# A change to a kernel

A Trainium2 kernel in raw Bass for eight cores. Each change is traced through the code before it is run; then its result is given, and at the end why.

## The inputs

From the reference program:

~~~python
kernel_name = 'mk_recurrent_d1_jaxref_2048_cbf732'
def setup_inputs(seed: int = 0):
    np.random.seed(seed)
    _w = jnp.asarray
    def _L0_attn_setup():
        import jax, jax.numpy as jnp
        import numpy as np
        D_MODEL = 2048
        NHEAD = 16
        LN_EPS = 1e-05
        key = jax.random.key(seed)
        ks = jax.random.split(key, 6)
        scale = 1.0 / np.sqrt(D_MODEL)
        return {'x': jax.random.normal(ks[0], (4, 4096, D_MODEL), dtype=jnp.float32), 'Wq': jax.random.normal(ks[1], (D_MODEL, D_MODEL), dtype=jnp.float32) * scale, 'Wv': jax.random.normal(ks[2], (D_MODEL, D_MODEL), dtype=jnp.float32) * scale, 'Wg': jax.random.normal(ks[3], (D_MODEL, D_MODEL), dtype=jnp.float32) * scale, 'Wo': jax.random.normal(ks[4], (D_MODEL, D_MODEL), dtype=jnp.float32) * scale, 'beta': jnp.full((NHEAD,), -0.2, dtype=jnp.float32), 'ln_g': jnp.ones((D_MODEL,), dtype=jnp.float32), 'ln_b': jnp.zeros((D_MODEL,), dtype=jnp.float32)}
    _L0_attn_in = _L0_attn_setup()
    def _L0_ffn_setup():
        import jax, jax.numpy as jnp
        import numpy as np
        DIM = 2048
        INNER = 4 * DIM
        EPS = 1e-05
        def simple_rms_norm(x):
            d = x.shape[-1]
            n = jnp.linalg.norm(x, axis=-1, keepdims=True)
            return x / jnp.maximum(n, 1e-12) * jnp.sqrt(jnp.asarray(d, x.dtype))
        def activation_quant(x):
            scale = 127.0 / jnp.clip(jnp.max(jnp.abs(x), axis=-1, keepdims=True), EPS)
            return jnp.clip(jnp.round(x * scale), -128, 127) / scale
        def weight_quant(w):
            scale = 1.0 / jnp.clip(jnp.mean(jnp.abs(w)), EPS)
            return jnp.clip(jnp.round(w * scale), -1, 1) / scale
        def ste(x, q):
            return x + jax.lax.stop_gradient(q - x)
        def bitlinear158(x, w):
            xn = simple_rms_norm(x)
            xq = ste(xn, activation_quant(xn))
            wq = ste(w, weight_quant(w))
            return jnp.einsum('bsi,oi->bso', xq, wq)
        key = jax.random.key(seed)
        k1, k2, k3 = jax.random.split(key, 3)
        x = jax.random.normal(k1, (4, 2048, DIM), dtype=jnp.float32)
        w1 = jax.random.normal(k2, (INNER, DIM), dtype=jnp.float32) * DIM ** (-0.5)
        w2 = jax.random.normal(k3, (DIM, INNER), dtype=jnp.float32) * INNER ** (-0.5)
        return {'x': x, 'w1': w1, 'w2': w2}
    _L0_ffn_in = _L0_ffn_setup()
    _d = {
        "L0_attn_x": _L0_attn_in["x"],
        "L0_attn_Wq": _L0_attn_in["Wq"],
        "L0_attn_Wv": _L0_attn_in["Wv"],
        "L0_attn_Wg": _L0_attn_in["Wg"],
        "L0_attn_Wo": _L0_attn_in["Wo"],
        "L0_attn_beta": _L0_attn_in["beta"],
        "L0_attn_ln_g": _L0_attn_in["ln_g"],
        "L0_attn_ln_b": _L0_attn_in["ln_b"],
        "L0_ffn_w1": _L0_ffn_in["w1"],
        "L0_ffn_w2": _L0_ffn_in["w2"],
    }
    _x0 = _d["L0_attn_x"]
    _d["L0_attn_x"] = jax.random.normal(jax.random.fold_in(jax.random.key(seed), 1), (2, 16384, 2048), dtype=_x0.dtype)
    del _x0
    return _d
~~~

## The kernel

This version passes the check below. Parts that the changes do not touch are left out, as marked.

~~~python
import numpy as np
import ml_dtypes
import concourse.bass as bass
import concourse.mybir as mybir
from concourse.bass_utils import run_bass_kernel_spmd
from contextlib import ExitStack
F32 = mybir.dt.float32
BF16 = mybir.dt.bfloat16
FP8 = mybir.dt.float8e4
I32 = mybir.dt.int32
AF = mybir.ActivationFunctionType
ALU = mybir.AluOpType
# ... lines 13 to 16 left out
TOK = 4096
# ... lines 18 to 21 left out
SQD = 45.254833995939045
# ... lines 23 to 29 stand in the diff
EARLY_AT = (0, 4, 10)
# ... lines 31 to 33 left out
        self.sem, self.n, self.table = sem, 0, table
    def up(self, *name, k=1):
        self.n += k
        if name:
            self.table[name] = self.n
        return k
    def mark(self, *name):
        self.table[name] = self.n
    def at(self, *name):
        return self.table.get(name, 1)
# ... lines 44 to 50 stand in the diff
    return [ABS_BASE[st] + g for g in share(ABS_SHARE[st], s)]
# ... lines 52 to 55 left out
    return [k for k in range(12, 25) if slot_step(k) == s]
# ... lines 57 to 62 stand in the diff
    return share(QUANT_SHARE[st], s)
def ring_attn(hf, st, c):
    return 64 * hf + 16 * st + c
# ... lines 66 to 83 left out
def quad_tile(qd, t):
    a, pz = divmod(qd, 2)
# ... lines 86 to 108 left out
def _program(nc, tables):
# ... lines 110 to 128 left out
    with ExitStack() as ctx:
        base = (nc.sbuf_base + 63) // 64 * 64
        spot = [0]
        def at(name, width, dtyp, off):
            return nc.alloc_sbuf_tensor_at(name, [128, width], dtyp, offset=base + off)
        OX, OY, ORING, OZ = 0, 65536, 131072, 147456
        OXT, OROW, OMACC, OBG, OQST, OP, OSM = 163840, 172032, 176128, 178176, 194560, 198656, 206848
        xn = at("xn", 32768, BF16, OX)
        y = at("y", 32768, BF16, OY)
        wr = [at(f"wr{i}", 2048, BF16, ORING + 4096 * i) for i in range(4)]
        sumy = at("sumy", 2048, F32, OZ)
        sumq = at("sumq", 2048, F32, OZ + 8192)
        xs = [at(f"xs{i}", 2048, F32, OZ + 8192 * i if i < 2 else OY + 8192 * (i - 2)) for i in range(4)]
        xt = [at(f"xt{i}", 512, F32, OXT + 2048 * i) for i in range(4)]
        xti = [at(f"xti{i}", 512, I32, OXT + 2048 * i) for i in range(4)]
        meanb = at("meanb", 512, F32, OROW)
        rsb = at("rsb", 512, F32, OROW + 2048)
        macc = [at("macc0", 512, F32, OMACC), at("macc1", 512, F32, OP + 4096)]
        bg = [at(f"bg{i}", 1024, F32, OBG + 4096 * i) for i in range(4)]
        bgi = [at(f"bgi{i}", 1024, I32, OBG + 4096 * i) for i in range(4)]
# ... lines 149 to 165 left out
        vt = [at(f"vt{i}", 512, F32, OX + 49152 + 2048 * i) for i in range(2)]
        sg = [at(f"sg{i}", 512, F32, OX + 53248 + 2048 * i) for i in range(2)]
        sin = [at(f"sin{i}", 512, BF16, OX + 57344 + 1024 * i) for i in range(4)]
# ... lines 169 to 175 left out
        sg4 = [at(f"sg4{i}", 512, F32, OX + 53248 + 2048 * i if i < 2 else OQST + 2048 * (i - 2)) for i in range(4)]
# ... lines 177 to 182 left out
        xres = [at(f"xres{i}", 512, F32, OP + 2048 * i) for i in range(4)]
# ... lines 184 to 218 left out
        BASE = [small(f"BASE{i}", 64, BF16) for i in range(2)]
        zsum = small("zsum", 8)
        cons = small("cons", 2)
        wcol = small("wcol", 8)
        fh = small("fh", 32)
        assert OSM + spot[0] <= 212800, spot[0]
        ps = [ctx.enter_context(nc.psum_tensor(f"ps{i}", [128, 512], F32)) for i in range(8)]
        def tally(name):
            return Tally(ctx.enter_context(nc.semaphore(name)), tables.setdefault(name, {}))
        T = tally("t_done")
        V = tally("v_done")
        S = tally("s_done")
# ... lines 231 to 234 left out
        P = tally("p_done")
        PF = [[tally(f"pref_loaded{h}{j}") for j in range(4)] for h in range(5)]
        BG = [tally(f"bg_loaded{i}") for i in range(4)]
# ... lines 238 to 241 left out
        XR = [tally(f"res_loaded{i}") for i in range(4)]
        SI = [tally(f"s_loaded{i}") for i in range(4)]
# ... lines 244 to 246 left out
        def xn_at(c, n):
            return xn[:, 2048 * c + 512 * n:2048 * c + 512 * n + 512]
        def y_at(c, n):
            return y[:, 2048 * c + 512 * n:2048 * c + 512 * n + 512]
        def tok(t, n):
            return t[:, 512 * n:512 * n + 512]
# ... lines 253 to 259 left out
        def unit(dram, blk, u):
            hi, th = QUADRANT[u // 4]
            oc = 8 * hi + 2 * (u % 4)
# ... lines 263 to 284 left out
        def sync(b):
            def load_x(n, m):
                i = 4 * n + m
                if n == 4 and m < 2:
                    b.wait_ge(V.sem, V.at("yg", 0, 63))
                elif i >= 4:
                    b.wait_ge(V.sem, V.at("xst", i - 4 if i < 6 else i - 2))
                r = 512 * n + 128 * m
                k = xs_at(i)
                b.dma_start(out=xs[k][:, :], in_=x_d[r:r + 128, :]).then_inc(XS[k].sem, XS[k].up("x", i, k=16))
# ... lines 295 to 309 stand in the diff
                if g < 4:
                    b.wait_ge(T.sem, T.at("pz", 22))
                elif g < 260:
# ... lines 313 to 315 left out
                b.dma_start(out=bg[g % 4][:, :], in_=bg_src(k)).then_inc(BG[g % 4].sem, BG[g % 4].up("bg", g, k=16))
# ... lines 317 to 337 left out
            for st in (GV, GG, GO):
                for s in range(64):
# ... lines 340 to 353 stand in the diff
                        load_pair(QUANT_BASE[st] + j)
                    if st == GO and s % 2 == 1:
# ... lines 356 to 359 left out
                b.wait_ge(T.sem, T.at("blk", r - 4))
# ... lines 361 to 393 left out
        def pool(b):
# ... lines 395 to 397 left out
                    b.wait_ge(T.sem, T.at("blk", r - 4))
                b.dma_start(out=wr[r % 4][:, :], in_=W_d[st][c]).then_inc(RG[r % 4].sem, RG[r % 4].up("w", r, k=16))
            def load_pref(g):
                old = home_before(g)
                if old >= 0:
                    b.wait_ge(T.sem, T.at("pz", old))
                elif PREF_HOME[g] == 4:
# ... lines 405 to 407 left out
                    b.dma_start(out=t[:, :], in_=xp_d[128 * i:128 * i + 128, :]).then_inc(sem.sem, sem.up("p", i, k=16))
# ... lines 409 to 415 stand in the diff
                if c == 0:
                    b.tensor_copy(tok(sumy, n), y_at(c, n)).then_inc(P.sem, P.up("sumy", hf, s))
                else:
                    b.wait_ge(P.sem, P.at("sumy", hf, s - 4))
                    b.tensor_tensor(tok(sumy, n), tok(sumy, n), y_at(c, n), ALU.add).then_inc(P.sem, P.up("sumy", hf, s))
# ... lines 421 to 424 left out
                    b.wait_ge(P.sem, P.at("sumq", hf, s - 4))
                b.tensor_tensor(tok(sumq, n), tok(sumq, n), sqt[s % 2][:, :], ALU.add).then_inc(P.sem, P.up("sumq", hf, s))
# ... lines 427 to 447 left out
            for k in range(16, 128):
                if k + 3 < 128:
                    load_w((k + 3) // 64, (k + 3) // 16 % 4, (k + 3) % 16)
                hf, st, c = k // 64, k // 16 % 4, k % 16
                if st == GV:
                    for s in range(4 * c, 4 * c + 4):
                        add_sum(hf, s)
# ... lines 455 to 460 stand in the diff
            for i in range(2):
                b.wait_ge(SS[i].sem, SS[i].at("s", 1, 14 + i))
            def load_xq(blk, c):
                i = 128 + 16 * blk + c
                b.wait_ge(V.sem, V.at("xqi", i - 4))
                b.wait_ge(S.sem, S.at("xq", i - 4))
                b.dma_start(out=xt[i % 4][:, :], in_=xT_d[blk, c]).then_inc(XP[i % 4].sem, XP[i % 4].up("xt", i, k=16))
# ... lines 468 to 478 left out
                        b.wait_ge(T.sem, T.at("up", 0, 63))
# ... lines 480 to 488 left out
            def load_units(blk, x):
                for j in range(4):
                    u = 4 * x + j
                    b.wait_ge(OS[j].sem, OS[j].n)
                    b.dma_start(out=two(xres[j][:, :]), in_=unit(xT_d, blk, u)).then_inc(XR[j].sem, XR[j].up("x", blk, u, k=16))
                    hi, th = QUADRANT[x]
                    oc, t0 = 8 * hi + 2 * j, 512 * (blk % 4) + 256 * th
                    b.dma_start(out=two(sin[j][:, :]), in_=s_d[blk // 4, oc:oc + 2, :, t0:t0 + 256].rearrange("o p t -> p o t")
# ... lines 497 to 508 stand in the diff
                b.dma_start(out=unit(out_d, blk, u), in_=two(xres[j][:, :])).then_inc(OS[j].sem, OS[j].up("o", blk, u, k=16))
# ... lines 510 to 518 left out
            for pz in range(4):
                for j in range(4):
                    oc = 4 * pz + j
                    if pz > 0:
                        b.wait_ge(OS[j].sem, OS[j].n)
                    b.dma_start(out=xres[j][:, :], in_=xT_d[0, oc]).then_inc(XR[j].sem, XR[j].up("x", 0, oc, k=16))
                    b.dma_start(out=sin[j][:, :], in_=s_d[0, oc, :, 0:512]).then_inc(SI[j].sem, SI[j].up("s", 0, oc, k=16))
                for qd in QUADS[pz]:
                    for i in range(5):
                        store_combo(qd, i)
# ... lines 529 to 535 stand in the diff
                    if blk == 1:
# ... lines 537 to 549 left out
        def vector(b):
            def own():
                b.wait_ge(V.sem, V.n)
# ... lines 553 to 555 left out
            def x_sub(n, m):
                i = 4 * n + m
                h = xs_at(i)
                b.wait_ge(XS[h].sem, XS[h].at("x", i))
                own()
                for k in range(4):
                    b.bn_stats(bst[:, 6 * k:6 * k + 6], xs[h][:, 512 * k:512 * k + 512]
                               ).then_inc(V.sem, V.up("xst", i))
                own()
                b.bn_aggr(mv[:, 2 * m:2 * m + 2], bst[:, :]).then_inc(V.sem, V.up())
                if m == 3:
                    own()
                    b.tensor_copy(MEAN[:, 4 * n:4 * n + 4], mv[:, 0:8:2]).then_inc(V.sem, V.up())
                    own()
                    b.tensor_copy(VAR[:, 4 * n:4 * n + 4], mv[:, 1:8:2]).then_inc(V.sem, V.up("xvar", n))
            def x_rows(n, banks):
                b.wait_ge(T.sem, T.at("bmean", n))
# ... lines 573 to 579 stand in the diff
            def x_max(n, c):
                i = 16 * n + c
# ... lines 582 to 587 stand in the diff
                    b.tensor_tensor(acc[:, :], acc[:, :], xsq[i % 2][:, :], ALU.max).then_inc(V.sem, V.up("xmax", i))
            def x_chunk(n, c):
                i = 16 * n + c
                t = xt[i % 4]
                b.wait_ge(XT[i % 4].sem, XT[i % 4].at("xt", i))
                own()
# ... lines 594 to 604 stand in the diff
                own()
                b.reciprocal(f[:, 16:24], f[:, 8:16]).then_inc(V.sem, V.up())
                own()
                b.scalar_tensor_tensor(f[:, 16:24], f[:, 0:8], 0.5, f[:, 16:24], ALU.mult, ALU.mult).then_inc(V.sem, V.up())
                own()
                b.scalar_tensor_tensor(f[:, 8:16], f[:, 8:16], 0.5, f[:, 16:24], ALU.mult, ALU.add).then_inc(V.sem, V.up())
            def x_final(n, bank):
                cc = slice(4 * n, 4 * n + 4)
                b.wait_ge(T.sem, T.at("mtr", n))
                own()
                b.reduce_max(fx[:, 0:4], ps[bank][:, :].rearrange("p (m f) -> p m f", m=4), AX.X
                             ).then_inc(V.sem, V.up("xmx", n))
                b.tensor_tensor(fx[:, 4:8], RS[:, cc], RS[:, cc], ALU.mult).then_inc(V.sem, V.up())
                own()
                b.scalar_tensor_tensor(fx[:, 4:8], VAR[:, cc], float(D), fx[:, 4:8], ALU.mult, ALU.mult
                                       ).then_inc(V.sem, V.up())
                own()
                b.tensor_scalar(fx[:, 0:8], fx[:, 0:8], 1e-34, None, ALU.max).then_inc(V.sem, V.up("xn2", n))
                b.wait_ge(S.sem, S.at("xnrm", n))
                refine(fx)
                own()
                b.tensor_scalar(fx[:, 12:16], fx[:, 12:16], 1e-12, None, ALU.max).then_inc(V.sem, V.up())
                own()
                b.reciprocal(fx[:, 16:20], fx[:, 12:16]).then_inc(V.sem, V.up())
                own()
                b.tensor_scalar(fx[:, 16:20], fx[:, 16:20], SQD, None, ALU.mult).then_inc(V.sem, V.up())
                own()
                b.tensor_tensor(fx[:, 20:24], fx[:, 8:12], RS[:, cc], ALU.mult).then_inc(V.sem, V.up())
                own()
                b.tensor_tensor(fx[:, 20:24], fx[:, 20:24], fx[:, 16:20], ALU.mult).then_inc(V.sem, V.up())
                own()
                b.tensor_scalar(fx[:, 20:24], fx[:, 20:24], 1e-5, None, ALU.max).then_inc(V.sem, V.up())
                own()
                b.reciprocal(fx[:, 0:4], fx[:, 20:24]).then_inc(V.sem, V.up())
                b.tensor_scalar(E1[:, cc], fx[:, 20:24], 1.0 / 127.0, None, ALU.mult).then_inc(V.sem, V.up())
                own()
                b.scalar_tensor_tensor(fx[:, 0:4], fx[:, 16:20], 127.0, fx[:, 0:4], ALU.mult, ALU.mult
                                       ).then_inc(V.sem, V.up())
                own()
                b.tensor_tensor(AQ[:, cc], fx[:, 0:4], RS[:, cc], ALU.mult).then_inc(V.sem, V.up("xfin", n))
# ... lines 645 to 697 left out
                b.wait_ge(X.sem, X.at("xt", i))
# ... lines 699 to 701 left out
                b.tensor_tensor(xti[i % 4][:, :], xt[i % 4][:, :], rsb[:, :], ALU.mult).then_inc(V.sem, V.up("xqi", i))
# ... lines 703 to 726 left out
            b.wait_ge(T.sem, T.at("pz", 23))
# ... lines 728 to 740 left out
# ... lines 741 to 753 stand in the diff
            def quant_share(st, s, n=64):
                for j in (quant_steps(st, s) if n == 64 else share(QUANT_SHARE[st], s, n)):
                    quant_pair(QUANT_BASE[st] + j)
            for hf in range(2):
                if hf == 1:
                    b.wait_ge(S.sem, S.at("abs", 255))
                    own()
                    b.reduce_sum(wcol[:, 0:1], absw[:, 0:128], AX.X).then_inc(V.sem, V.up())
                    b.reduce_sum(wcol[:, 1:2], absw[:, 128:256], AX.X).then_inc(V.sem, V.up("wtot"))
                    b.wait_ge(T.sem, T.at("wtot"))
                    own()
# ... lines 765 to 773 stand in the diff
                        quant_share(Q, s)
                for s, (c, n) in enumerate(steps(hf, GV)):
# ... lines 776 to 779 left out
                    b.wait_ge(T.sem, T.at("mm", hf, GV, s))
# ... lines 781 to 798 left out
                b.wait_ge(P.sem, P.at("sumq", hf, 63))
                for n in range(4):
                    own()
                    b.tensor_tensor(nrmt[n % 2][:, :], tok(sumy, n), tok(sumy, n), ALU.mult).then_inc(V.sem, V.up())
                    b.wait_ge(T.sem, T.at("ymsq", hf, n))
                    own()
                    b.scalar_tensor_tensor(tok(sumq, n), ps[4 + n][:, :], 1.0 / D, nrmt[n % 2][:, :],
# ... lines 806 to 812 stand in the diff
                    b.wait_ge(V.sem, V.at("nrm2", hf, s))
                    b.scalar_tensor_tensor(y_at(c1, n1), nrmt[s % 2][:, :], lnb[:, c1:c1 + 1], gate[s % 4][:, :],
                                           ALU.add, ALU.mult).then_inc(V.sem, V.up("yg", hf, s))
                for s, (c, n) in enumerate(steps(hf, GG)):
                    own()
                    b.tensor_tensor(nrmt[s % 2][:, :], y_at(c, n), tok(sumy, n), ALU.subtract
                                    ).then_inc(V.sem, V.up("nrm1", hf, s))
# ... lines 820 to 825 stand in the diff
                        quant_share(GG, s)
# ... lines 827 to 844 stand in the diff
# ... lines 845 to 847 left out
                        quant_share(GO, s)
# ... lines 849 to 852 left out
                b.wait_ge(T.sem, T.at("up", blk, ic))
# ... lines 854 to 859 left out
            def up_stats(blk, ic):
# ... lines 861 to 871 left out
                elif blk > 0:
                    b.tensor_tensor(hsum[p][:, :], hsum[p][:, :], hsq[i % 2][:, :], ALU.add
                                    ).then_inc(V.sem, V.up("acc", blk, ic))
# ... lines 875 to 900 stand in the diff
# ... lines 901 to 919 left out
            def t_ops(blk, p, k0, k1):
                (ha, ta, sign), (hb, tb) = (T_PAIR[p][0] + (T_PAIR[p][2],)), T_PAIR[p][1]
                for kc in range(k0, k1):
# ... lines 923 to 926 left out
                        b.wait_ge(T.sem, T.at("blk", ring_down(blk, 8 * p0 + 2 * a0 + 1)))
                    b.tensor_tensor(t_at(t), h_at(blk, 32 * ha + kc)[:, 256 * ta:256 * ta + 256],
                                    h_at(blk, 32 * hb + kc)[:, 256 * tb:256 * tb + 256],
                                    ALU.add if sign > 0 else ALU.subtract).then_inc(V.sem, V.up("t", blk, p, kc))
            def part(t, i):
                return t[:, 512 * i:512 * i + 512]
# ... lines 933 to 939 stand in the diff
                b.tensor_tensor(two(vt[u % 2][:, :]), two(vt[u % 2][:, :]), e2_half(QUADRANT[u // 4][1]), ALU.mult
# ... lines 941 to 1069 left out
        def scalar(b):
            def own():
                b.wait_ge(S.sem, S.n)
# ... lines 1073 to 1078 left out
            def x_rs(n):
                b.wait_ge(V.sem, V.at("xvar", n))
                own()
                b.activation(lnv[:, :], VAR[:, 4 * n:4 * n + 4], AF.Ln, bias=eps).then_inc(S.sem, S.up())
                own()
                b.activation(RS[:, 4 * n:4 * n + 4], lnv[:, :], AF.Exp, scale=-0.5).then_inc(S.sem, S.up("xrs", n))
            def x_nrm(n):
                b.wait_ge(V.sem, V.at("xn2", n))
                b.activation(fx[:, 8:16], fx[:, 0:8], AF.Sqrt).then_inc(S.sem, S.up("xnrm", n))
            def x_sq(n, c):
                i = 16 * n + c
                b.wait_ge(V.sem, V.at("xc", i))
                if i >= 2:
                    b.wait_ge(V.sem, V.at("xmax", i - 2))
                b.activation(xsq[i % 2][:, :], xt[i % 4][:, :], AF.Square).then_inc(S.sem, S.up("xsq", i))
# ... lines 1094 to 1108 left out
            def pref_base(g):
# ... lines 1110 to 1112 left out
                    b.wait_ge(T.sem, T.at("pz", g - 2))
                for jj in range(4):
                    b.activation(BASE[p][:, 16 * jj:16 * jj + 16], expc[p][:, 16 * jj:16 * jj + 16], AF.Exp,
                                 bias=pbias[p][:, jj:jj + 1]).then_inc(S.sem, S.up("base", g))
# ... lines 1117 to 1123 left out
            def evac(hf, st, s, c, n, bank):
                b.wait_ge(T.sem, T.at("mm", hf, st, s))
                if st == Q:
                    if hf == 1 and s == 0:
                        b.wait_ge(T.sem, T.at("mm", 0, GO, 63))
# ... lines 1129 to 1135 left out
                else:
# ... lines 1137 to 1140 left out
                    b.activation(sst[c % 2][:, 512 * n:512 * n + 512], ps[bank][:, :], AF.Copy
                                 ).then_inc(S.sem, S.up("ev", hf, st, s))
            def absmean(st, s):
                for g in abs_share(st, s):
# ... lines 1145 to 1150 stand in the diff
                for c in range(16):
                    x_sq(n, c)
# ... lines 1153 to 1184 left out
            def q_conv(blk, c):
                i = 128 + 16 * blk + c
                b.wait_ge(V.sem, V.at("xqi", i))
                if blk < 2 and c == 0:
                    b.wait_ge(T.sem, T.at("mm", 1, GG, 63))
                b.activation(xq[blk % 2][:, 512 * c:512 * c + 512], xti[i % 4][:, :], AF.Copy
                             ).then_inc(S.sem, S.up("xq", i))
# ... lines 1192 to 1200 stand in the diff
                        b.wait_ge(P.sem, P.at("sumq", hf, s - 2))
                    if hf == 1 and s < 2:
                        b.wait_ge(SS[1].sem, SS[1].at("s", 0, 15))
                    if c == 0:
                        b.activation(tok(sumq, n), y_at(c, n), AF.Square).then_inc(S.sem, S.up("ysq", hf, s))
                    else:
# ... lines 1207 to 1237 stand in the diff
                i = 64 * blk + ic
# ... lines 1239 to 1255 left out
                    square(blk, ic)
# ... lines 1257 to 1262 stand in the diff
                                q_conv(blk + 1, k)
# ... lines 1264 to 1271 left out
                for n in range(128 if blk else 64):
# ... lines 1273 to 1283 left out
                    else:
                        kc, th = half_of(n)
                        b.activation(h_at(blk, kc)[:, 256 * th:256 * th + 256], qh[n % 4][:, :], AF.Copy
# ... lines 1287 to 1289 left out
                for u in range(16):
# ... lines 1291 to 1303 stand in the diff
            b.wait_ge(V.sem, V.at("init"))
            def spread(bank, src, n):
                for m in range(4):
                    mm = b.matmul(ps[bank][:, 128 * m:128 * m + 128], wide(src[:, 4 * n + m:4 * n + m + 1]), ident[:, :],
                                  start=True, stop=True)
                return mm
            def x_rows(n, banks):
                b.wait_ge(S.sem, S.at("xrs", n))
                if n > 0:
                    b.wait_ge(V.sem, V.at("rsb", n - 1))
                spread(banks[0], MEAN, n).then_inc(T.sem, T.up("bmean", n))
                spread(banks[1], RS, n).then_inc(T.sem, T.up("brs", n))
            def x_maxes(n, bank):
                b.wait_ge(V.sem, V.at("xmax", 16 * n + 15))
                for m in range(4):
                    mm = b.matmul(ps[bank][:, 128 * m:128 * m + 128], macc_of(n)[:, 128 * m:128 * m + 128], ident[:, :],
                                  start=True, stop=True)
                mm.then_inc(T.sem, T.up("mtr", n))
            def pref_group(g):
                b.wait_ge(S.sem, S.at("base", g))
                for jj in range(4):
                    i = 4 * g + jj
                    for k in range(4):
                        mm = b.matmul(ps[4 + k][0:16, :], BASE[g % 2][:, 16 * jj:16 * jj + 16],
# ... lines 1328 to 1337 left out
                mm.then_inc(T.sem, T.up("mm", hf, st, s))
# ... lines 1339 to 1357 left out
                    b.wait_ge(P.sem, P.at("xn", 16 * n + 15))
# ... lines 1359 to 1375 left out
            for dc in range(16):
                mm = b.matmul(ps[7][:, 16 * dc:16 * dc + 16], zb[0:16, 128 * dc:128 * dc + 128], id16[0:16, :],
# ... lines 1378 to 1380 left out
            for hf in range(2):
                if hf == 1:
                    for s, (c, n) in enumerate(steps(1, Q)):
                        if s == 1:
# ... lines 1385 to 1394 stand in the diff
                    if s >= 4:
                        b.wait_ge(V.sem, V.at("scan", hf, s - 4))
                    else:
                        b.wait_ge(S.sem, S.at("ev", hf, Q, 63))
                        b.wait_ge(V.sem, V.at("xmx", 3 if hf == 0 else 7))
                    if hf == 0 and n == 0:
# ... lines 1401 to 1403 left out
                        for dc in range(16):
                            mm = b.matmul(ps[4][:, c:c + 1], wr[r % 4][:, 128 * dc:128 * dc + 128],
                                          zT[:, 16 * dc + c:16 * dc + c + 1], start=(dc == 0), stop=(dc == 15))
                        mm.then_inc(T.sem, T.up("carry", c))
                    project(hf, GV, s, c, n, s % 4)
                for s, (c, n) in enumerate(steps(hf, GG)):
                    if s >= 4:
                        b.wait_ge(S.sem, S.at("ev", hf, GG, s - 4))
# ... lines 1412 to 1435 stand in the diff
                    if c == 0:
                        b.wait_ge(V.sem, V.at("yg", hf, 60 + n))
                    project(hf, GO, s, c, n, s % 4)
            def up(blk, ic):
                r = ring_up(blk, ic // 2)
                bank = up_bank(blk, ic)
                if ic >= EARLY + 4 or 4 <= ic < EARLY:
                    b.wait_ge(V.sem, V.at("u", blk, ic - 4))
                elif ic >= EARLY and blk == 0:
                    b.wait_ge(S.sem, S.at("ev", 1, GO, 60 + ic - EARLY))
                elif ic >= EARLY and blk == 1:
                    b.wait_ge(V.sem, V.at("v", 0, 8 + ic - EARLY))
                elif ic >= EARLY:
                    b.wait_ge(V.sem, V.at("sum", blk - 1, 8 + ic - EARLY))
                elif blk == 0:
                    b.wait_ge(V.sem, V.at("qrow", 1, 2))
                elif blk == 1:
                    b.wait_ge(V.sem, V.at("u", 0, EARLY - 4 + ic))
                elif blk == 2:
                    b.wait_ge(V.sem, V.at("qrow", 2, 2))
                else:
                    b.wait_ge(V.sem, V.at("u", blk - 1, 60 + ic))
                if ic % 2 == 0:
                    b.wait_ge(RF[r % 4].sem, RF[r % 4].at("w", r))
                if ic == 0:
                    b.wait_ge(S.sem, S.at("xq", 128 + 16 * blk + 15))
                for dc in range(16):
                    mm = b.matmul(ps[bank][:, :], wf[r % 4][:, 2048 * (ic % 2) + 128 * dc:2048 * (ic % 2) + 128 * dc + 128],
                                  xq[blk % 2][:, 512 * dc:512 * dc + 512], start=(dc == 0), stop=(dc == 15))
                mm.then_inc(T.sem, T.up("up", blk, ic))
                if ic % 2 == 1:
                    T.mark("blk", r)
# ... lines 1468 to 1503 left out
                        mm.then_inc(T.sem, T.up("blk", r))
# ... lines 1505 to 1556 left out
                            mm.then_inc(T.sem, T.up("blk", r))
# ... lines 1558 to 1594 left out
        xc = np.ascontiguousarray(x[seq, t0:t0 + TOK])
# ... lines 1596 to 1610 left out
~~~

## The check

Each version is built for the chip and then run in the instruction-level simulator with its race detector on. The run must end, and the outputs must be finite and agree with the reference within bounds. A version can fail by a data race, a semaphore race, a deadlock, NaN or inf, wrong values, a read of memory that it has not written, or a refusal by the build. The simulator fills memory that was never written with NaN and refuses most reads of bytes that still belong to an earlier tile.

## Change 1, to the kernel above

~~~diff
--- before.py
+++ after.py
@@ -23,7 +23,7 @@
 SQI = 90.50966799187809
 Q, GV, GG, GO = 0, 1, 2, 3
 ABS_SHARE = {0: 24, 1: 90, 2: 100, 3: 42}
-QUANT_SHARE = {0: 42, 1: 16, 2: 14, 3: 32, 4: 24}
+QUANT_SHARE = {0: 36, 1: 20, 2: 20, 3: 32, 4: 20}
 EARLY = 8
 NE = EARLY // 2
 SPLIT = 5
@@ -44,7 +44,7 @@
 def share(total, s, steps=64):
     return range(total * s // steps, total * (s + 1) // steps)
 ABS_BASE = {0: 0, 1: 24, 2: 114, 3: 214}
-QUANT_BASE = {0: 0, 1: 42, 2: 58, 3: 72, 4: 104}
+QUANT_BASE = {0: 0, 1: 36, 2: 56, 3: 76, 4: 108}
 def abs_share(st, s):
     if st == 0:
         return [ABS_BASE[0] + g for g in share(ABS_SHARE[0], s - 48, 16)] if s >= 48 else []
@@ -57,6 +57,10 @@
 def home_before(g):
     old = [i for i in range(g) if PREF_HOME[i] == PREF_HOME[g]]
     return old[-1] if old else -1
+def o0_step(i):
+    return 5 + i * 58 // 63
+def o0_chunks(s):
+    return [divmod(i + 64, 16) for i in range(64) if o0_step(i) == s]
 def quant_steps(st, s):
     if st == Q:
         return share(QUANT_SHARE[Q], s, 56) if s < 56 else []
@@ -295,15 +299,15 @@
             def load_xt(n, c):
                 i = 16 * n + c
                 if i >= 4:
-                    if i < 68:
-                        b.wait_ge(P.sem, P.at("xn", i - 4))
-                    else:
-                        b.wait_ge(V.sem, V.at("xn", i - 4))
+                    b.wait_ge(P.sem, P.at("xn", i - 4))
                     b.wait_ge(S.sem, S.at("xsq", i - 4))
                 b.dma_start(out=xt[i % 4][:, :], in_=xT_d[n, c]).then_inc(XT[i % 4].sem, XT[i % 4].up("xt", i, k=16))
             def load_xq(blk, c):
                 i = 128 + 16 * blk + c
-                b.wait_ge(V.sem, V.at("xn", i - 4) if i < 132 else V.at("xqi", i - 4))
+                if i < 132:
+                    b.wait_ge(P.sem, P.at("xn", i - 4))
+                else:
+                    b.wait_ge(V.sem, V.at("xqi", i - 4))
                 b.wait_ge(S.sem, S.at("xq", i - 4) if i >= 132 else S.at("xsq", i - 4))
                 b.dma_start(out=xt[i % 4][:, :], in_=xT_d[blk, c]).then_inc(XT[i % 4].sem, XT[i % 4].up("xt", i, k=16))
             def load_bg(g, k):
@@ -340,14 +344,14 @@
                     for g in abs_share(st, s):
                         load_bg(g, g)
                     if st == GO:
-                        n, r = 4 + s // 16, s % 16
                         if s < 4:
                             load_x(4, s)
-                        if n < 7 and r in (8, 10, 12, 14):
-                            load_x(n + 1, (r - 8) // 2)
-                        if r >= 8:
-                            load_xt(n, 2 * (r - 8))
-                            load_xt(n, 2 * (r - 8) + 1)
+                            load_xt(4, s)
+                        for n, c in o0_chunks(s):
+                            if (n, c) < (7, 12):
+                                load_xt(n + (c + 4) // 16, (c + 4) % 16)
+                            if n < 7 and c in (1, 2, 5, 8):
+                                load_x(n + 1, (1, 2, 5, 8).index(c))
             for st in range(4):
                 for s in range(64):
                     for j in quant_steps(st, s):
@@ -409,7 +413,9 @@
             def x_norm(n, c):
                 i = 16 * n + c
                 b.wait_ge(V.sem, V.at("xc", i))
-                b.tensor_tensor(xn_at(c, n), xt[i % 4][:, :], rsb[:, :], ALU.mult).then_inc(P.sem, P.up("xn", i))
+                if n >= 4 and c == 0:
+                    b.wait_ge(T.sem, T.at("mm", 0, GG, 60 + n - 4))
+                b.tensor_tensor(xn_at(c, n % 4), xt[i % 4][:, :], rsb[:, :], ALU.mult).then_inc(P.sem, P.up("xn", i))
             def add_sum(hf, s):
                 c, n = divmod(s, 4)
                 b.wait_ge(V.sem, V.at("y", hf, s))
@@ -455,6 +461,10 @@
                         if c > 0:
                             add_square(hf, s)
                 if st == GO:
+                    if hf == 0:
+                        for s in range(4 * c, 4 * c + 4):
+                            for xnn, xc in o0_chunks(s):
+                                x_norm(xnn, xc)
                     b.wait_ge(S.sem, S.at("ev", hf, GO, 4 * c + 3))
                     b.dma_start(out=s_d[hf, c], in_=sst[c % 2][:, :]
                                 ).then_inc(SS[c % 2].sem, SS[c % 2].up("s", hf, c, k=16))
@@ -497,12 +507,13 @@
                                 ).then_inc(SI[j].sem, SI[j].up("s", blk, u, k=16))
             def finish(blk, u):
                 j = u % 4
+                t = sg4[j if blk else j % 2]
                 b.wait_ge(S.sem, S.at("silu", blk, u))
                 b.wait_ge(SI[j].sem, SI[j].at("s", blk, u))
-                b.tensor_tensor(sg4[j][:, :], sg4[j][:, :], sin[j][:, :], ALU.mult).then_inc(P.sem, P.up("gs", blk, u))
+                b.tensor_tensor(t[:, :], t[:, :], sin[j][:, :], ALU.mult).then_inc(P.sem, P.up("gs", blk, u))
                 b.wait_ge(XR[j].sem, XR[j].at("x", blk, u))
                 b.wait_ge(P.sem, P.at("gs", blk, u))
-                b.tensor_tensor(xres[j][:, :], xres[j][:, :], sg4[j][:, :], ALU.add).then_inc(P.sem, P.up("fin", blk, u))
+                b.tensor_tensor(xres[j][:, :], xres[j][:, :], t[:, :], ALU.add).then_inc(P.sem, P.up("fin", blk, u))
             def store_unit(blk, u):
                 j = u % 4
                 b.wait_ge(P.sem, P.at("fin", blk, u))
@@ -529,7 +540,8 @@
                     load_quad(qd + 1)
                 for j in range(4):
                     oc = 4 * pz + j
-                    b.wait_ge(V.sem, V.at("out", 0, oc))
+                    finish(0, oc)
+                    b.wait_ge(P.sem, P.at("fin", 0, oc))
                     b.dma_start(out=out_d[0, oc], in_=xres[j][:, :]).then_inc(OS[j].sem, OS[j].up("o", 0, oc, k=16))
             for blk in range(1, 8):
                 for ic in range(EARLY, 64):
@@ -573,7 +585,7 @@
                 own()
                 b.tensor_copy(meanb[:, :], ps[banks[0]][:, :]).then_inc(V.sem, V.up("meanb", n))
                 b.wait_ge(T.sem, T.at("brs", n))
-                if 0 < n <= 4:
+                if n > 0:
                     b.wait_ge(P.sem, P.at("xn", 16 * n - 1))
                 own()
                 b.tensor_copy(rsb[:, :], ps[banks[1]][:, :]).then_inc(V.sem, V.up("rsb", n))
@@ -582,6 +594,8 @@
                 b.wait_ge(S.sem, S.at("xsq", i))
                 own()
                 acc = macc_of(n)
+                if c == 0 and n > 4:
+                    b.wait_ge(T.sem, T.at("mtr", n - 1))
                 if c == 0:
                     b.tensor_copy(acc[:, :], xsq[i % 2][:, :]).then_inc(V.sem, V.up("xmax", i))
                 else:
@@ -594,11 +608,6 @@
                 b.tensor_tensor(t[:, :], t[:, :], meanb[:, :], ALU.subtract).then_inc(V.sem, V.up("xc", i))
                 if c > 0:
                     x_max(n, c - 1)
-                if n >= 4:
-                    if c == 0:
-                        b.wait_ge(T.sem, T.at("mm", 0, GG, 60 + n - 4))
-                    b.wait_ge(V.sem, V.at("xc", i))
-                    b.tensor_tensor(xn_at(c, n % 4), t[:, :], rsb[:, :], ALU.mult).then_inc(V.sem, V.up("xn", i))
                 if c == 15:
                     x_max(n, c)
             def refine(f):
@@ -741,13 +750,9 @@
             def quant_pair(j):
                 for hh in range(2):
                     g = 256 + 2 * j + hh
-                    b.wait_ge(BG[g % 4].sem, BG[g % 4].at("bg", g))
-                    col = wcol[:, 4:5] if j < 64 else wcol[:, 5:6]
-                    own()
-                    b.tensor_scalar(bgi[g % 4][:, :], bg[g % 4][:, :], col, None, ALU.mult).then_inc(V.sem, V.up())
+                    b.wait_ge(S.sem, S.at("qs", g))
                     if hh == 0 and j >= 2:
                         b.wait_ge(QS[j % 2].sem, QS[j % 2].at("q", j - 2))
-                    own()
                     b.tensor_scalar(qst[j % 2][:, 1024 * hh:1024 * hh + 1024], bgi[g % 4][:, :], 1.0, -1.0,
                                     ALU.min, ALU.max, saturate=False).then_inc(V.sem, V.up("qf", g))
                 V.mark("quant", j)
@@ -765,9 +770,9 @@
                     b.tensor_scalar(wcol[:, 2:4], ps[4][:, 0:2], 1.0 / (INNER * D), 1e-5, ALU.mult, ALU.max
                                     ).then_inc(V.sem, V.up("wmean"))
                     own()
-                    b.reciprocal(wcol[:, 4:6], wcol[:, 2:4]).then_inc(V.sem, V.up())
+                    b.reciprocal(wcol[:, 4:6], wcol[:, 2:4]).then_inc(V.sem, V.up("wscale"))
                     for s in range(64):
-                        if s == 4:
+                        if s == 0:
                             x_final(7, 5)
                             own()
                             b.tensor_scalar(E1[:, :], E1[:, :], wcol[:, 2:3], None, ALU.mult).then_inc(V.sem, V.up("e1"))
@@ -806,7 +811,6 @@
                                            ALU.mult, ALU.subtract).then_inc(V.sem, V.up())
                     own()
                     b.tensor_scalar(tok(sumq, n), tok(sumq, n), 0.0, None, ALU.max).then_inc(V.sem, V.up("yvar", hf, n))
-                b.wait_ge(S.sem, S.at("yrs", hf))
                 def gated(s):
                     c1, n1 = divmod(s, 4)
                     b.wait_ge(S.sem, S.at("ev", hf, GG, s))
@@ -820,6 +824,8 @@
                     if s > 0:
                         gated(s - 1)
                     b.wait_ge(V.sem, V.at("nrm1", hf, s))
+                    if s < 4:
+                        b.wait_ge(S.sem, S.at("yrs", hf, s))
                     b.scalar_tensor_tensor(nrmt[s % 2][:, :], nrmt[s % 2][:, :], lng[:, c:c + 1], tok(sumq, n),
                                            ALU.mult, ALU.mult).then_inc(V.sem, V.up("nrm2", hf, s))
                     if hf == 1:
@@ -827,18 +833,16 @@
                 gated(63)
                 for s in range(64):
                     if hf == 0:
-                        n, r = 4 + s // 16, s % 16
                         if s < 4:
                             x_sub(4, s)
-                        if r == 3 and n > 4:
-                            x_final(n - 1, 5)
-                        if r == 7:
-                            x_rows(n, (6, 7))
-                        if r >= 8:
-                            x_chunk(n, 2 * (r - 8))
-                            x_chunk(n, 2 * (r - 8) + 1)
-                        if n < 7 and r in (9, 11, 13, 15):
-                            x_sub(n + 1, (r - 9) // 2)
+                        for n, c in o0_chunks(s):
+                            if c == 0:
+                                x_rows(n, (6, 7))
+                            x_chunk(n, c)
+                            if n > 4 and c == 3:
+                                x_final(n - 1, 5)
+                            if n < 7 and c in (1, 4, 7, 10):
+                                x_sub(n + 1, (1, 4, 7, 10).index(c))
                     else:
                         if s in (3, 36):
                             q_rows(s // 32, (5, 6, 7))
@@ -875,26 +879,13 @@
             def down_evac(blk, pz):
                 def scale(j):
                     b.wait_ge(T.sem, T.at("down", blk, pz))
+                    if 4 * pz + j >= 2:
+                        b.wait_ge(S.sem, S.at("silu", blk, 4 * pz + j - 2))
                     own()
                     b.tensor_tensor(vt[j % 2][:, :], ps[4 * (pz % 2) + j][:, :], e2b[:, :], ALU.mult
                                     ).then_inc(V.sem, V.up("v", blk, 4 * pz + j))
-                def finish(j):
-                    oc = 4 * pz + j
-                    b.wait_ge(S.sem, S.at("silu", blk, oc))
-                    b.wait_ge(SI[j].sem, SI[j].at("s", blk, oc))
-                    b.tensor_tensor(sg[j % 2][:, :], sg[j % 2][:, :], sin[j][:, :], ALU.mult).then_inc(V.sem, V.up())
-                    b.wait_ge(XR[j].sem, XR[j].at("x", blk, oc))
-                    own()
-                    b.tensor_tensor(xres[j][:, :], xres[j][:, :], sg[j % 2][:, :], ALU.add
-                                    ).then_inc(V.sem, V.up("out", blk, oc))
-                scale(0)
-                scale(1)
-                finish(0)
-                scale(2)
-                finish(1)
-                scale(3)
-                finish(2)
-                finish(3)
+                for j in range(4):
+                    scale(j)
             def combo(qd, piece):
                 i, q = divmod(piece, 4)
                 k = (5 * qd + i) % 4
@@ -933,7 +924,7 @@
             def out_unit(blk, u, x, y):
                 if u >= 2:
                     b.wait_ge(S.sem, S.at("silu", blk, u - 2))
-                elif blk > 1:
+                else:
                     b.wait_ge(S.sem, S.at("silu", blk - 1, 14 + u))
                 b.tensor_tensor(vt[u % 2][:, :], x, y, ALU.add).then_inc(V.sem, V.up("sum", blk, u))
                 b.wait_ge(V.sem, V.at("sum", blk, u))
@@ -1145,6 +1136,15 @@
                     b.wait_ge(BG[g % 4].sem, BG[g % 4].at("bg", g))
                     b.activation(bg[g % 4][:, :], bg[g % 4][:, :], AF.Abs, accum_out=absw[:, g:g + 1]
                                  ).then_inc(S.sem, S.up("abs", g))
+            def quant_scale(st, s, n=64):
+                for j in (quant_steps(st, s) if n == 64 else share(QUANT_SHARE[st], s, n)):
+                    j += QUANT_BASE[st]
+                    for g in (256 + 2 * j, 257 + 2 * j):
+                        b.wait_ge(BG[g % 4].sem, BG[g % 4].at("bg", g))
+                        if g == 256:
+                            b.wait_ge(V.sem, V.at("wscale"))
+                        b.activation(bgi[g % 4][:, :], bg[g % 4][:, :], AF.Copy,
+                                     scale=wcol[:, 4:5] if j < 64 else wcol[:, 5:6]).then_inc(S.sem, S.up("qs", g))
             order = q0_steps()
             x_rs(0)
             for n in range(4):
@@ -1192,9 +1192,11 @@
             for hf in range(2):
                 if hf == 1:
                     for s, (c, n) in enumerate(steps(1, Q)):
-                        if s == 4:
+                        if s == 2:
                             x_nrm(7)
                         evac(1, Q, s, c, n, s % 4)
+                        if s >= 2:
+                            quant_scale(Q, s - 2)
                 for s, (c, n) in enumerate(steps(hf, GV)):
                     b.wait_ge(V.sem, V.at("y", hf, s))
                     if s >= 6:
@@ -1207,31 +1209,37 @@
                         b.activation(sqt[s % 2][:, :], y_at(c, n), AF.Square).then_inc(S.sem, S.up("ysq", hf, s))
                     if hf == 0:
                         absmean(GV, s)
+                    else:
+                        quant_scale(GV, s)
                 for s, (c, n) in enumerate(steps(hf, GG)):
                     evac(hf, GG, s, c, n, s % 4)
                     if s == 3:
-                        b.wait_ge(V.sem, V.at("yvar", hf, 3))
-                        b.activation(sumq[:, :], sumq[:, :], AF.Ln, bias=eps).then_inc(S.sem, S.up())
-                        own()
-                        b.activation(sumq[:, :], sumq[:, :], AF.Exp, scale=-0.5).then_inc(S.sem, S.up("yrs", hf))
+                        for k in range(4):
+                            b.wait_ge(V.sem, V.at("yvar", hf, k))
+                            b.activation(tok(sumq, k), tok(sumq, k), AF.Ln, bias=eps).then_inc(S.sem, S.up())
+                            own()
+                            b.activation(tok(sumq, k), tok(sumq, k), AF.Exp, scale=-0.5).then_inc(S.sem, S.up("yrs", hf, k))
                     if hf == 0:
                         absmean(GG, s)
+                    else:
+                        quant_scale(GG, s)
                 for s, (c, n) in enumerate(steps(hf, GO)):
-                    if hf == 0:
-                        xnn, r = 4 + s // 16, s % 16
-                        if r == 3 and xnn > 4:
-                            x_nrm(xnn - 1)
-                        if r == 5:
-                            x_rs(xnn)
-                        if r >= 8:
-                            x_sq(xnn, 2 * (r - 8))
-                            x_sq(xnn, 2 * (r - 8) + 1)
                     evac(hf, GO, s, c, n, s % 4)
                     if hf == 0:
+                        if s == 4:
+                            x_rs(4)
+                        for xnn, xc in o0_chunks(s):
+                            x_sq(xnn, xc)
+                            if xnn > 4 and xc == 3:
+                                x_nrm(xnn - 1)
+                            if xnn < 7 and xc == 11:
+                                x_rs(xnn + 1)
                         absmean(GO, s)
-                    elif s % 2 == 1 and s > 3:
-                        k = (s - 5) // 2
-                        q_conv(k // 16, k % 16)
+                    else:
+                        if s % 2 == 1 and s > 3:
+                            k = (s - 5) // 2
+                            q_conv(k // 16, k % 16)
+                        quant_scale(GO, s)
             for k in (30, 31):
                 q_conv(1, k % 16)
             def square(blk, ic):
@@ -1257,6 +1265,8 @@
             for blk in range(8):
                 for ic in range(EARLY if blk else 0, 64):
                     up_act(blk, ic)
+                    if blk == 0 and ic % 2 == 1:
+                        quant_scale(4, ic // 2, 32)
                     if 1 <= blk < 7:
                         for k in range(16):
                             if q_step(blk, k) == ic:
@@ -1291,13 +1301,13 @@
                     b.wait_ge(V.sem, V.at("v", blk, u))
                     if blk == 0:
                         if u >= 2:
-                            b.wait_ge(V.sem, V.at("out", 0, u - 2))
+                            b.wait_ge(P.sem, P.at("fin", 0, u - 2))
                         b.activation(sg[u % 2][:, :], vt[u % 2][:, :], AF.Silu).then_inc(S.sem, S.up("silu", 0, u))
                     else:
                         if u >= 4:
                             b.wait_ge(P.sem, P.at("fin", blk, u - 4))
-                        elif blk > 1:
-                            b.wait_ge(P.sem, P.at("fin", blk - 1, 12 + u))
+                        else:
+                            b.wait_ge(P.sem, P.at("fin", blk - 1, 12 + u if blk > 1 else 15))
                         b.activation(sg4[u % 4][:, :], vt[u % 2][:, :], AF.Silu).then_inc(S.sem, S.up("silu", blk, u))
         def tensor(b):
             b.wait_ge(CL.sem, CL.at("all"))
@@ -1385,10 +1395,9 @@
                             b.wait_ge(V.sem, V.at("wtot"))
                             b.matmul(ps[4][:, 0:2], ones[:, :], wcol[:, 0:2], start=True, stop=True
                                      ).then_inc(T.sem, T.up("wtot"))
-                        if s == 3:
                             x_maxes(7, 5)
                         b.wait_ge(S.sem, S.at("ev", 1, Q, s - 4) if s >= 4 else S.at("ev", 0, GO, 60 + s))
-                        b.wait_ge(V.sem, V.at("xn", 16 * (4 + n) + 15))
+                        b.wait_ge(P.sem, P.at("xn", 16 * (4 + n) + 15))
                         project(1, Q, s, c, n, s % 4)
                 for s, (c, n) in enumerate(steps(hf, GV)):
                     r = ring_attn(hf, GV, c)
@@ -1412,24 +1421,26 @@
                     else:
                         b.wait_ge(V.sem, V.at("scan", hf, 60 + s))
                     project(hf, GG, s, c, n, s % 4)
-                    if s == 3:
-                        b.wait_ge(P.sem, P.at("sumy", hf, 63))
+                    if s == 2:
                         for k in range(4):
+                            b.wait_ge(P.sem, P.at("sumy", hf, 60 + k))
                             b.matmul(ps[4 + k][:, :], ones[:, :], tok(sumy, k), start=True, stop=True
                                      ).then_inc(T.sem, T.up("ymean", hf, k))
-                    if s == 4:
-                        b.wait_ge(P.sem, P.at("sumq", hf, 63))
+                    if s == 3:
                         for k in range(4):
+                            b.wait_ge(P.sem, P.at("sumq", hf, 60 + k))
                             b.wait_ge(V.sem, V.at("ymean", hf, k))
                             b.matmul(ps[4 + k][:, :], ones[:, :], tok(sumq, k), start=True, stop=True
                                      ).then_inc(T.sem, T.up("ymsq", hf, k))
                 for s, (c, n) in enumerate(steps(hf, GO)):
                     if hf == 0:
-                        xnn, r = 4 + s // 16, s % 16
-                        if r == 2 and xnn > 4:
-                            x_maxes(xnn - 1, 5)
-                        if r == 7:
-                            x_rows(xnn, (6, 7))
+                        if s == 5:
+                            x_rows(4, (6, 7))
+                        for xnn, xc in o0_chunks(s):
+                            if xnn > 4 and xc == 0:
+                                x_maxes(xnn - 1, 5)
+                            if xnn < 7 and xc == 15:
+                                x_rows(xnn + 1, (6, 7))
                     elif s in (2, 34):
                         q_rows(s // 32, (5, 6, 7))
                     b.wait_ge(S.sem, S.at("ev", hf, GO, s - 4) if s >= 4 else S.at("ev", hf, GG, 60 + s))
~~~

### Trace

1. The hunks, in order.
- `QUANT_SHARE`, `QUANT_BASE`: new split of the pairs over five stages.
- `o0_step`, `o0_chunks`: new schedule for x chunks n = 4..7 in GO, hf 0.
- `load_xt`, `load_xq`: waits on "xn" move from V to P.
- sync GO loop: `load_x`, `load_xt` on the new schedule (xs, xt).
- pool `x_norm`: serves n ≥ 4 as well, writes `xn_at(c, n % 4)`, called in GO.
- pool `finish`: also for blk 0 (sg4[0..1], sin, xres, P "gs", "fin").
- vector `x_rows`, `x_max`, `x_chunk`: P "xn" wait widened, T "mtr" wait added, xn write removed.
- `quant_pair`: multiply moves to scalar `quant_scale` (bg, bgi, wcol, S "qs", V "wscale").
- `x_final(7, 5)` at s 0; "yrs" split per k.
- vector GO loop rescheduled (ps5, ps6, ps7).
- `down_evac`, `out_unit`, silu: waits on S "silu", P "fin".
- scalar GO loop rescheduled.
- tensor: `x_maxes(7, 5)` at s 1; ymean at s 2, ymsq at s 3 (ps4..7); GO loop rescheduled.

2. Shares. 36+20+20+32+20 = 128; running sums 0, 36, 56, 76, 108 equal `QUANT_BASE`. `o0_step(0)` = 5, `o0_step(63)` = 5+58 = 63. Steps holding two chunks: i·58//63 repeats when the remainder stays under 63, at (0,1) step 5, (13: 754//63 = 11, 12: 696//63 = 11) step 16, and so on. Every i in 0..63 gets one step.

3. xt ring. `load_xt(4, 0..3)` gives i = 64..67, waiting P "xn" 60..63, which pool made in the first half. At chunk (n, c) sync loads chunk +4, up to (7,11) loading (7,15), i = 127. Each load waits P "xn" i−4 and S "xsq" i−4, the two last readers of the slot. `load_xq` for i = 128..131 waits P "xn" 124..127, now produced by `x_norm(7, 12..15)`. All keys have a producer.

4. Pool order in GO. For k = 48+c pool first runs `load_w(k+3)`, waiting T "blk" k−1, the GO weights c−1, that is tensor step 4c−1. Then `x_norm` for steps 4c..4c+3, then waits "ev" 4c+3. Does tensor step 4c−1 need any later pool work? Tensor `x_rows(5)` comes at chunk i = 15, step 5+870//63 = 18; it needs "xrs" 5 (scalar at i = 11, step 15) and V "rsb" 4. "xrs" 5 needs `x_sub(5,3)` at i = 10, needing `load_x(5,3)` at i = 8, behind `load_xt` i = 76, waiting P "xn" 72 (step 12, pool c = 3, needs tensor step 11). Steps descend along the chain, so no cycle forms. Vector `x_rows(5)` at i = 16 (step 19) waits P "xn" 79 (step 18, c = 4, needs tensor step 15).

5. Scalar and tensor in GO. `x_maxes(4, 5)` at i = 16, step 19, waits "xmax" 79, which needs "xsq" 79 at scalar step 18, after "ev" 18. `x_sq` for i = 80 at scalar step 19 needs V "xc" 80, after "brs" 5 from tensor step 18. `x_nrm(4)` at i = 19 follows `x_final(4)`'s "xn2", also at i = 19; vector's `x_chunk(5,3)` needs only "xsq" 82. "ev" s−4 never runs ahead of its producer.

6. ps5 and macc. Is ps5 overwritten before `x_final(n−1)` reads it? `x_maxes(5,5)` at i = 32 waits "xmax" 95, a V value later than "xmx" 4 (i = 19), so the read is done. `x_maxes(7,5)` likewise follows "xmx" 6. macc rewritten at c = 0 waits "mtr" n−1, the new line in `x_max`. ps6/ps7 rewritten by `x_rows` wait V "rsb" n−1. Tensor `x_rows(4)` comes at GO step 5, after the step-0 wait on V "yg" 60, later than vector's ymsq reads.

7. RS and fx. Scalar `x_rs(n+1)` writes other columns than `x_final(n−1)` reads. rsb is overwritten only after P "xn" 16n−1, the last pool reader. Pool reads rsb after "xc" i; `x_chunk` opens with `own()`, so "xc" implies the rsb copy finished.

8. xn overwrite. `x_norm` at c = 0 waits T "mm" GG 60+n−4, the last GG read of token block n%4. Later c follow it on pool behind that blocking wait. Tensor hf 1 Q waits P "xn" 16(4+n)+15.

9. hf 1 Q start. Tensor s = 1: "wtot" matmul to ps4, then `x_maxes(7,5)` on ps5. Vector: reads ps4, "wscale", then at s = 0 `x_final(7,5)`, waiting "mtr" 7 (tensor s 1) and "xnrm" 7 (scalar s 2, after evac 0 and 1). Banks 4 and 5 differ. Scalar `quant_scale(Q,0)` is empty, (Q,1) holds share 0..1 → j = 0 at s = 3, waiting "wscale". Scalar covers steps 0..61, beyond the 56 used. `load_bg`'s wait for g ≥ 260 is left out; vector "qf" remains the last reader of the slot. For g = 256..259 the load follows "abs"; scalar writes bgi after its own BG wait.

10. `quant_scale` operand. Copy with a [128,1] fp32 scale from wcol, fp32 SBUF in, int32 SBUF out, in place at equal addresses. The Trainium skill, ScalarE: Activation LUTs, allows per-partition pointer scale; rounding of the fp32→int32 write the Trainium skill does not say. If scalar truncated where vector rounded, weights would be wrong. This stays open. Vector's clip reads bgi after S "qs" g. With `own()` gone, qst halves are disjoint and reuse waits QS j−2.

11. GG statistics. Tensor s = 2 writes ps4..7 waiting "sumy" 60+k. ps4 held the hf 0 carry columns; project steps 0..2 waited "scan" 60..62, after their readers. ymsq at s = 3 overwrites ps4+k after V "ymean" k. Does moving them earlier block? They need only pool GV work and vector "ymean", neither needing GG step 3. Pool's add_sum 60..63 sits at k = 31, after `load_w(34)` waiting "blk" 30. Scalar at s = 3 waits "yvar" k, which needs "ymsq" from tensor s = 3, already past project 3. Vector's nrm2 for s<4 has n = s and waits "yrs" s; later steps stand behind those waits. sumq rewritten by scalar after "yvar" k, which implies "ymsq" k read it.

12. blk 0 tail. sg4[0..1] are the bytes of sg[0..1] (OX+53248). Silu u waits "v" u and P "fin" u−2, freeing sg[u%2]. Vector scale waits "silu" u−2 before rewriting vt. Pool `finish(0,oc)` in order 0..15 needs silu oc, needing fin oc−2, earlier on pool. In each pz pool first runs `store_combo` for its quads; vector's ordering of combos against `down_evac` is left out. The old code already had pool wait on vector's "out" there; now vector's scale(2) of pz needs pool past the stores of pz. A cycle needs those combos to follow `down_evac(0,pz)`; but then the old stores before "out" waits still worked, so the printed lines do not settle it.

13. blk 1 entry. Silu u<4 waits "fin" (0,15), freeing sg; `out_unit` u<2 waits "silu" (0,14+u), freeing vt. Both keys exist.

14. Weighing. No printed line shows a certain fault; every moved read has a wait on its new producer. Possible faults: a cycle at the blk 0 tail (step 12), then scalar rounding (step 10). The riskiest new access is pool's `xn_at(c, n % 4)` write over GG operands, closed by the wait on T "mm" GG 60+n−4. The forecast is a pass.

Verdict before the run: it passes the check (chance of passing: 57 in 100).

### Result

The version read memory that it had not written, or went out of bounds.

~~~text
RuntimeError: Attempt to read data for sbuf tensor sg40_148 (id: 111) accessed memory that's potentially conflicting with
  - sg0_129 (line 137, 
~~~

## Trying a fix

The message refuses a read of `sg40_148` (id 111), because its bytes conflict with `sg0_129`. Line 137 stands in the `sg0` entry and is the `return` of `at`; the rest is cut. `sg[0]` and `sg4[0]` both start at OX + 53248. For blk 0 scalar writes Silu into `sg[u % 2]`, so the bytes belong to `sg0`. The new pool `finish` then takes `t = sg4[j if blk else j % 2]` and its first `tensor_tensor` reads `sg40`, which nothing has written since. The removed vector `finish` read `sg[j % 2]`. Step 12 noted the equal bytes but not the two owners. The repair must name one tensor for both engines. Changing the reader keeps the blk 0 writer as it was. `sg[1]` and `sg4[1]` have the same slip, which this line also cures. `bgi`, `xt`, `vt`, `sin` and `xres` are written and read under one name in the printed new accesses.

~~~diff
--- before.py
+++ after.py
@@ -508,5 +508,5 @@
             def finish(blk, u):
                 j = u % 4
-                t = sg4[j if blk else j % 2]
+                t = sg4[j] if blk else sg[j % 2]
                 b.wait_ge(S.sem, S.at("silu", blk, u))
                 b.wait_ge(SI[j].sem, SI[j].at("s", blk, u))
~~~

Pool now reads, rewrites and reads again the tensor that scalar wrote, in the same bytes and behind the same waits. No space or count changes. For blk 0, `scale` at unit 4*pz+3 needs "fin" only up to 4*pz-1, so the tail should not deadlock unless left-out combos run later than expected. Later blocks and the int32 rounding of `quant_scale` may still hide a fault, since the run stopped before outputs were compared. A pass is likelier than not. Chance of passing: 76 in 100.

The patched version passed the check.

The pass confirms that one name for writer and reader satisfies the ownership check, and that the blk 0 tail ends with outputs within bounds in the simulator; the patched version was not run on a chip. Bytes, instructions and waits are as before, so the patch only quiets the check. It gives up no overlap and no part of the change. The index 1 half was not tested alone.

## Why change 1 failed

The rule is the simulator's, from the message: in most reads, bytes must be read under the name that wrote them last. Before the change, vector's `finish` read `sg[j % 2]`, the name that scalar's blk 0 silu writes; for blk ≥ 1 both sides used `sg4`. By the code, a chip would read the same bytes after the same wait on S "silu", so the fault is the checker's only (not run).

The trace in hindsight. Step 12 took equal addresses as enough and went on to the waits. It did not ask who writes those bytes under the name `sg4` before pool's first read. The diff shows the new reader and leaves the blk 0 silu out of its changed lines, so the refusal was certain on every schedule, and step 14's "No printed line shows a certain fault" is false.

Step 2 also has a false remark: "when the remainder stays under 63" holds for every i as worded, so it picks out no step; chunks i and i + 1 share a step when i·58 mod 63 is below 5. Its pairs at steps 5 and 16 are right.

Step 12 also says that vector's `scale(2)` of pz "needs pool past the stores of pz", which is false. That `scale` is unit 4·pz + 2 and waits for "silu" 4·pz, which needs "fin" only up to 4·pz − 2. Pool makes that count in the pass before, so the wait does not reach the stores of pz.

The two open suspicions, the blk 0 cycle and scalar rounding, concern lines that the patched version keeps. Neither failed in the simulator, which settles nothing for rounding on a chip.

To carry over. When a change touches a write or a read of bytes that several tensors share, on the same engine or on another, compare the name in the last writing line with the name in the reading line; equal addresses do not satisfy the simulator's ownership check.
